# A change to a kernel

A Trainium2 kernel in raw Bass. Each change is traced through the code before it is run; then its result is given, and at the end why.

## The inputs

The reference program's inputs, by name, type and shape:

~~~text
x: float32 [8, 112, 512]
ctx_2048: float32 [8, 375, 512]
mask_BxS2_bf1: bool [8, 375]
L0_xattn_Wq: float32 [512, 512]
L0_xattn_Wk: float32 [512, 512]
L0_xattn_Wv: float32 [512, 512]
L0_xattn_Wo: float32 [512, 512]
L0_xattn_ln_gamma: float32 [512]
L0_xattn_ln_beta: float32 [512]
L0_xattn_gate: float32 [1]
~~~

## The kernel

This version passes the check below. Parts that the changes do not touch are left out, as marked.

~~~python
from contextlib import ExitStack
import concourse.bass as bass
from concourse import mybir
F32 = mybir.dt.float32
F32R = mybir.dt.float32r
U8 = mybir.dt.uint8
ALU = mybir.AluOpType
ACT = mybir.ActivationFunctionType
AX = mybir.AxisListType
HEADS = 16
PER_QUAD = 4
EPS = 1e-5
MASKED = 2.0 ** 127 * 1.5
LEAST_MAX = -(2.0 ** 126)
DMA = 16
def build(nc, x, xT, ctx_in, mask4, wqT, wkT, wvT, woT, gamma, beta, gate, masks_dram, out):
    B, T, D = x.shape
    S = ctx_in.shape[1]
    C = 3
    P = S // C
    KB = D // 128
    HD = D // HEADS
    Q = HEADS // PER_QUAD
    SCALE = float(HD) ** -0.5
    LOOPS = (B - 4) // 2
    PACKED = 3 * HD + 1
    SE = S + S % 2
    assert P * C == S and Q == KB and PER_QUAD * HD == 128 and B % 2 == 0 and B >= 6 and (C + 1) * T <= 512
    with ExitStack() as stack:
        def sb(name, shape, dt=F32):
            return stack.enter_context(nc.sbuf_tensor(name, shape, dt))
        def sem(name):
            return stack.enter_context(nc.semaphore(name))
        ident = sb("ident", [128, 128])
        raw = sb("raw", [128, 2, KB, D])
        wk_hi, wk_lo = sb("wk_hi", [128, KB, D], F32R), sb("wk_lo", [128, KB, D], F32R)
        wv_hi, wv_lo = sb("wv_hi", [128, KB, D], F32R), sb("wv_lo", [128, KB, D], F32R)
        wq_hi, wq_lo = sb("wq_hi", [128, KB, D], F32R), sb("wq_lo", [128, KB, D], F32R)
        wo_hi, wo_lo = sb("wo_hi", [128, KB, D], F32R), sb("wo_lo", [128, KB, D], F32R)
        gam = sb("gam", [128, KB])
# ... lines 41 to 48 stand in the diff
        neg_mean = sb("neg_mean", [P, C])
# ... lines 50 to 55 stand in the diff
        xt_hi, xt_lo = sb("xt_hi", [128, KB, 2 * T], F32R), sb("xt_lo", [128, KB, 2 * T], F32R)
        q_hi, q_lo = sb("q_hi", [128, Q, 2 * T], F32R), sb("q_lo", [128, Q, 2 * T], F32R)
        k_hi, k_lo = sb("k_hi", [128, 2, S], F32R), sb("k_lo", [128, 2, S], F32R)
        kp = sb("kp", [128, HEADS, SE], F32R)
        qp = sb("qp", [128, HEADS, T], F32R)
        v = sb("v", [P, 2, C, D])
        z_first = v[:, 1, :, :]
        probs = sb("probs", [128, 2, PER_QUAD, S])
        probs_t = sb("probs_t", [P, PER_QUAD, C, T])
        row_max = sb("row_max", [T, 2, PER_QUAD])
        nbias = sb("nbias", [T, 2, PER_QUAD])
        row_sum = sb("row_sum", [T, 2, PER_QUAD])
        row_inv = sb("row_inv", [T, 2, PER_QUAD])
        ot_hi = sb("ot_hi", [128, 2, Q, T], F32R)
        ot_lo = sb("ot_lo", [128, 2, Q, T], F32R)
        rows = sb("rows", [T, D])
        mask_u8 = rows[0:B, :].bitcast(U8)[:, 0:PER_QUAD * S]
        ps_s = stack.enter_context(nc.psum_tensor("ps_s", [128, PER_QUAD, 512], F32))
        ps_t = stack.enter_context(nc.psum_tensor("ps_t", [128, 2, 512], F32))
        ps = stack.enter_context(nc.psum_tensor("ps", [128, 2, 512], F32))
        ps_o = ps_t[:, 0, C * T:C * T + T]
        ctx_loaded, xt_loaded, x_loaded = sem("ctx_loaded"), sem("xt_loaded"), sem("x_loaded")
        ctx1_loaded = sem("ctx1_loaded")
        small_loaded, mask_loaded = sem("small_loaded"), sem("mask_loaded")
        raw_loaded = [sem(f"raw_loaded{i}") for i in range(2)]
        mask_stored = sem("mask_stored")
        k_packed = [sem(f"k_packed{q}") for q in range(Q)]
# ... lines 83 to 101 stand in the diff
            return 2 * j + 1
        def even_slot(j):
            return 2 * j + 2
        block = stack.enter_context(nc.Block())
        @block.sync
        def _(sp):
            def load_ctx(b):
                sp.dma_start(z[:, :, :], ctx_in[b].rearrange("(p c) d -> p c d", c=C)).then_inc(ctx_loaded, DMA)
            def load_xt(p):
                sp.dma_start(xt[:, :, :], xT[p].rearrange("(k p) t -> p k t", p=128)).then_inc(xt_loaded, DMA)
            def load_weight(i, w):
                sp.dma_start(raw[:, i, :, :], w.rearrange("(k p) n -> p k n", p=128)).then_inc(raw_loaded[i], DMA)
            def pack_q(q, par):
                for lines, src in ((0, q_hi), (1, q_hi), (2, q_lo)):
                    sp.dma_start(qp[lines * HD:(lines + 1) * HD, PER_QUAD * q:PER_QUAD * (q + 1), :].bitcast(F32),
                                 src[:, q, par * T:(par + 1) * T].bitcast(F32)).then_inc(q_packed[q], DMA)
            def pack_k(q, b):
                for lines, src in ((0, k_hi), (1, k_lo), (2, k_hi)):
                    sp.dma_start(kp[lines * HD:(lines + 1) * HD, PER_QUAD * q:PER_QUAD * (q + 1), 0:S].bitcast(F32),
                                 src[:, q % 2, :].bitcast(F32)).then_inc(k_packed[q], DMA)
                sp.dma_start(kp[3 * HD:3 * HD + 1, PER_QUAD * q:PER_QUAD * (q + 1), 0:S].bitcast(F32),
                             masks_dram[b].rearrange("(o g s) -> o g s", o=1, g=PER_QUAD)).then_inc(k_packed[q], DMA)
            def next_q(b, q, par_next, pair_next):
                count = fixed(sp, 4 * b + q + 1)
                sp.wait_ge(mask_stored, DMA)
                sp.wait_ge(s_done, count)
                count = fixed(sp, 4 * pair_next + q + 1)
# ... lines 129 to 131 left out
            def next_k(b, q):
                count = fixed(sp, 4 * (b - 1) + q + 1)
                sp.wait_ge(mask_stored, DMA)
                sp.wait_ge(s_done, count)
                count = fixed(sp, 4 * b + q + 1)
# ... lines 137 to 139 left out
            def slot(b, par_next, pair_next, first=False, last=False, xt_pair=None, load_ahead=True):
                if not first:
                    next_k(b, 3)
                else:
                    sp.wait_ge(kl_ready, 4)
                    pack_k(3, 0)
                if xt_pair is not None:
                    count = fixed(sp, xt_pair - 1)
                    sp.wait_ge(mask_stored, DMA)
                    sp.wait_ge(xl_ready, count)
                    load_xt(xt_pair)
                if not last:
                    next_q(b, 0, par_next, pair_next)
                if not first:
                    count = fixed(sp, b)
                    sp.wait_ge(mask_stored, DMA)
                    sp.wait_ge(y_ready, count)
                    sp.dma_start(out[b - 1], rows[:, :]).then_inc(out_stored, DMA)
                if not last:
                    next_q(b, 1, par_next, pair_next)
                    next_k(b + 1, 0)
                    next_q(b, 2, par_next, pair_next)
                if not first:
                    count = fixed(sp, DMA * b)
                    sp.wait_ge(mask_stored, DMA)
                    sp.wait_ge(out_stored, count)
                sp.dma_start(rows[:, :], x[b]).then_inc(x_loaded, DMA)
                if not last:
                    next_k(b + 1, 1)
                    next_q(b, 3, par_next, pair_next)
                    if load_ahead:
                        count = fixed(sp, 4 * (b + 3))
                        sp.wait_ge(mask_stored, DMA)
# ... lines 173 to 183 stand in the diff
            sp.wait_ge(wl_ready, KB)
            load_weight(0, wvT)
# ... lines 186 to 206 stand in the diff
                slot(even_slot(j), 1, j + 1)
            slot(B - 3, 0, LOOPS + 1, load_ahead=False)
            slot(B - 2, 1, LOOPS + 1, load_ahead=False)
            slot(B - 1, 0, 0, last=True)
            sp.wait_ge(y_ready, B)
            sp.dma_start(out[B - 1], rows[:, :]).then_inc(out_stored, DMA)
            sp.wait_ge(out_stored, DMA * B)
        @block.tensor
        def _(pe):
            def part3(dst, lhs, rhs, first, last):
                nc.tensor.matmul(dst, lhs[0], rhs[0], start=first, stop=False)
                nc.tensor.matmul(dst, lhs[0], rhs[1], start=False, stop=False)
                return nc.tensor.matmul(dst, lhs[1], rhs[0], start=False, stop=last)
            def project_k(q, par, bank, ks=range(KB)):
                for k in ks:
                    cols = slice(128 * q, 128 * (q + 1))
                    mm = part3(ps[:, bank, 0:SE], (wk_hi[:, k, cols], wk_lo[:, k, cols]),
                               (zt_hi[:, par, k, :], zt_lo[:, par, k, :]), k == 0, k == KB - 1)
                if ks[-1] == KB - 1:
                    mm.then_inc(k_done, 1)
            def project_v(c, par, bank, ks=range(KB)):
                for k in ks:
                    keys = slice(P * c, P * (c + 1))
                    mm = part3(ps[0:P, bank, 0:D], (zt_hi[:, par, k, keys], zt_lo[:, par, k, keys]),
                               (wv_hi[:, k, :], wv_lo[:, k, :]), k == 0, k == KB - 1)
                if ks[-1] == KB - 1:
                    mm.then_inc(v_done, 1)
            def project_q(q, bank, ks=range(KB)):
                for k in ks:
                    cols = slice(128 * q, 128 * (q + 1))
                    mm = part3(ps[:, bank, 0:2 * T], (wq_hi[:, k, cols], wq_lo[:, k, cols]),
                               (xt_hi[:, k, :], xt_lo[:, k, :]), k == 0, k == KB - 1)
                if ks[-1] == KB - 1:
                    mm.then_inc(q_done, 1)
            def project_out(par, bank, ks=range(KB)):
                for k in ks:
                    mm = part3(ps[0:T, bank, 0:D], (ot_hi[:, par, k, :], ot_lo[:, par, k, :]),
                               (wo_hi[:, k, :], wo_lo[:, k, :]), k == 0, k == KB - 1)
                if ks[-1] == KB - 1:
                    mm.then_inc(y_done, 1)
            def transpose_z(k, dst, src=z):
                for c in range(C):
# ... lines 249 to 260 stand in the diff
                for g in range(PER_QUAD):
                    if not first:
                        pe.wait_ge(exp_ready, 4 * (4 * b + q - 1) + g + 1)
                    h = PER_QUAD * q + g
                    mm = nc.tensor.matmul(ps_s[0:T, g, 0:SE], qp[0:PACKED, h, :], kp[0:PACKED, h, :],
                                          start=True, stop=True)
                mm.then_inc(s_done, 1)
            def transpose_p(n, par, g):
                for c in range(C):
                    mm = nc.tensor.transpose(ps_t[0:P, g % 2, T * c:T * (c + 1)],
                                             probs[0:T, par, g, P * c:P * (c + 1)], ident[0:T, 0:T])
                mm.then_inc(t_done, 1)
            def transpose_first(n, par, first=False):
                pe.wait_ge(p_ready, 4 * n + 1)
                if not first:
                    pe.wait_ge(pt_ready, 4 * n - 1)
                    pe.wait_ge(ol_ready, n)
# ... lines 278 to 289 left out
            def times_v(b, q, par):
                n = 4 * b + q
                pe.wait_ge(pt_ready, 4 * n + 4)
                for c in range(C):
                    for g in range(PER_QUAD):
                        h = PER_QUAD * q + g
                        mm = nc.tensor.matmul(ps_o[HD * g:HD * (g + 1), :], v[:, par, c, HD * h:HD * (h + 1)],
                                              probs_t[:, g, c, :], start=(c == 0), stop=(c == C - 1))
                mm.then_inc(o_done, 1)
            def slot(b, par, first=False, last=False, with_z=True):
                with_q = par == 1 and not last
                with_z = with_z and not last
# ... lines 302 to 310 stand in the diff
                if not first:
                    transpose_second(n - 1, 1)
                project_v(1, par, 0, [1, 2, 3])
                if not first:
                    times_v(b - 1, 3, 1 - par)
                pe.wait_ge(v_ready, 3 * b + 1)
                project_v(2, par, 1, [0, 1])
                project_v(2, par, 1, [2, 3])
                pe.wait_ge(v_ready, 3 * b + 2)
                project_k(3, par, 0)
# ... lines 321 to 327 left out
                if not first:
                    pe.wait_ge(ol_ready, n)
                    if with_z:
                        pe.wait_ge(kl_ready, 4 * b + 4)
                    else:
                        pe.wait_ge(v_ready, 3 * b + 3)
                    project_out(1 - par, other, [0, 1])
                pe.wait_ge(v_ready, 3 * b + 3)
                times_v(b, 0, par)
# ... lines 337 to 349 stand in the diff
                if not last:
                    if with_q:
                        pe.wait_ge(ql_ready, q_count(b) + 1)
                    elif with_z and not first:
# ... lines 354 to 359 stand in the diff
                    project_k(0, 1 - par, 0, [1, 2, 3])
                times_v(b, 1, par)
                if with_q:
# ... lines 363 to 369 stand in the diff
                        pe.wait_ge(kl_ready, 4 * (b + 1) + 1)
                    else:
                        pe.wait_ge(y_ready, b)
                    project_k(1, 1 - par, other, [0])
                if not last:
                    project_k(1, 1 - par, other, [1, 2, 3])
                scores(b, 3)
                transpose_first(n + 2, 0)
                if with_q:
                    if with_z:
# ... lines 380 to 386 stand in the diff
                    pe.wait_ge(kl_ready, 4 * (b + 1) + 2)
# ... lines 388 to 399 stand in the diff
                        pe.wait_ge(kl_ready, 4 * (b + 1) + 2)
                    else:
                        pe.wait_ge(kl_ready, 4 * (b + 1) + 1)
# ... lines 403 to 409 stand in the diff
                    project_v(0, 1 - par, 1, [1, 2, 3])
                else:
                    times_v(b, 2, par)
            def q_count(b):
                return 2 * (b + 1)
            pe.wait_ge(xl0_ready, 1)
            for k in range(KB):
                pe.wait_ge(wl_ready, k + 1)
                project_q(0, 0, [k])
            pe.wait_ge(ident_ready, 1)
            pe.wait_ge(consts_ready, 4)
            pe.wait_ge(z_ready, 1)
            transpose_z(0, ps_s[:, 0, :])
            transpose_z(1, ps_s[:, 1, :])
            project_q(1, 1)
            transpose_z(2, ps_s[:, 2, :])
# ... lines 426 to 457 stand in the diff
                slot(even_slot(j), 0)
            xt_count = lambda b: (b - 1) // 2 + 1
            slot(B - 3, 1)
            slot(B - 2, 0, with_z=False)
            slot(B - 1, 1, last=True)
            n = 4 * B - 1
            transpose_first(n, 1)
            pe.wait_ge(kl_ready, 4 * B)
            project_out(1, 0, [0, 1])
            transpose_second(n, 1)
            project_out(1, 0, [2])
            times_v(B - 1, 3, 1)
            pe.wait_ge(ol_ready, n + 1)
# ... lines 471 to 492 stand in the diff
            def exps(n, par, heads):
                for g in heads:
                    if g == 0:
                        act.wait_ge(nbias_ready, n + 1)
                    nc.scalar.activation(probs[0:T, par, g, :], ps_s[0:T, g, 0:S], ACT.Exp,
                                         bias=nbias[:, par, g:g + 1], scale=SCALE,
                                         accum_out=row_sum[:, par, g:g + 1]).then_inc(exp_ready, 1)
            def copy_pt(n, heads):
                for g in heads:
                    act.wait_ge(t_done, 4 * n + g + 1)
                    nc.scalar.activation(probs_t[:, g, :, :].rearrange("p c t -> p (c t)"),
                                         ps_t[0:P, g % 2, 0:C * T], ACT.Copy).then_inc(pt_ready, 1)
            def slot(b, par, first=False, last=False, with_z=True):
                n = 4 * b
                with_q = par == 1 and not last
                with_z = with_z and not last
                if not first:
# ... lines 510 to 514 left out
                if not first:
                    high_o(n - 1, 1 - par, 3)
                copy_v(b, par, 2, 1)
# ... lines 518 to 528 stand in the diff
                    next_q(b, 1, 1)
                copy_pt(n + 1, [0, 1, 2, 3])
                exps(n + 2, 0, [0])
                if not last:
# ... lines 533 to 539 stand in the diff
                high_o(n + 1, par, 1)
                if not last:
# ... lines 542 to 554 stand in the diff
                else:
                    exps(n + 3, 1, [1])
                    if not last:
# ... lines 558 to 597 stand in the diff
                slot(even_slot(j), 0)
            slot(B - 3, 1)
            slot(B - 2, 0, with_z=False)
            slot(B - 1, 1, last=True)
            n = 4 * B - 1
            copy_pt(n, [0, 1, 2, 3])
# ... lines 604 to 622 stand in the diff
                dve.wait_ge(max_ready, n + 1)
                nc.vector.tensor_scalar(nbias[:, par, :], row_max[:, par, :], LEAST_MAX, -SCALE, ALU.max,
                                        ALU.mult).then_inc(nbias_ready, 1)
# ... lines 626 to 628 left out
            def ln_statistics(b, src=z):
                for c in range(C):
                    nc.vector.bn_stats(stats[:, c, :], src[:, c, :]).then_inc(stats_ready, 1)
                count = fixed(dve, C * (b + 1))
                dve.wait_ge(ctx_loaded, DMA)
                dve.wait_ge(stats_ready, count)
                for c in range(C):
                    nc.vector.bn_aggr(mv[:, c, :], stats[:, c, :]).then_inc(mv_ready, 1)
                dve.wait_ge(mv_ready, C * (b + 1))
                nc.vector.tensor_scalar(neg_mean[:, :], mv[:, :, 0], -1.0, None, ALU.mult).then_inc(ln_stats, 1)
                nc.vector.tensor_scalar(var_eps[:, :], mv[:, :, 1], EPS, None, ALU.add).then_inc(ln_stats, 1)
# ... lines 640 to 646 stand in the diff
                with_z = with_z and not last
                base = 2 * (b + 1)
                maxima(n, 0)
                if with_z:
                    if first:
                        dve.wait_ge(z_ready, 2)
                    dve.wait_ge(ctx_loaded, DMA * (b + 2))
                    ln_statistics(b + 2)
                inverses(n, 0)
                if not first:
                    low_o(n - 1, 1 - par, 3)
# ... lines 658 to 669 stand in the diff
                    low_q(base, 1, 1)
                maxima(n + 2, 0)
                if not last:
                    low_k(b + 1, 0, 0)
                inverses(n + 2, 0)
# ... lines 675 to 741 stand in the diff
                slot(even_slot(j), 0)
            slot(B - 3, 1)
            slot(B - 2, 0, with_z=False)
            slot(B - 1, 1, last=True)
            n = 4 * B - 1
            low_o(n, 1, 3)
            residual(B - 1, 0)
        @block.gpsimd
        def _(pool):
            def normalise(b, src=z):
                pool.wait_ge(ln_stats, 2 * (b + 1))
                nc.gpsimd.tensor_tensor(rstd[:, :], var_eps[:, :], minus_half[:, :], ALU.pow).then_inc(rstd_ready, 1)
                count = fixed(pool, b + 1)
                pool.wait_ge(consts_ready, 4)
                pool.wait_ge(rstd_ready, count)
                for c in range(C):
                    last = nc.gpsimd.tensor_scalar(src[:, c, :], src[:, c, :], neg_mean[:, c:c + 1], rstd[:, c:c + 1],
                                                   ALU.add, ALU.mult)
                last.then_inc(z_ready, 1)
            def split_xt(pair):
                pool.wait_ge(xt_loaded, DMA * (pair + 1))
                count = fixed(pool, 4 * pair)
                pool.wait_ge(consts_ready, 4)
                pool.wait_ge(q_done, count)
                nc.gpsimd.tensor_copy(xt_hi[:, :, :], xt[:, :, :]).then_inc(xh_ready, 1)
                pool.wait_ge(xh_ready, pair)
                nc.gpsimd.tensor_tensor(xt_lo[:, :, :], xt[:, :, :], xt_hi[:, :, :].bitcast(F32),
                                        ALU.subtract).then_inc(xl_ready, 1)
            def normalise_probs(n, par):
                count = fixed(pool, n + 1)
                pool.wait_ge(consts_ready, 4)
                pool.wait_ge(inv_ready, count)
# ... lines 774 to 786 stand in the diff
            pool.wait_ge(consts_ready, 2)
            nc.gpsimd.memset(ident[:, :], 0.0).then_inc(ident_zero, 1)
            pool.wait_ge(ident_zero, 1)
            nc.gpsimd.affine_select(out=ident[:, :], in_=ident[:, :], compare_op=ALU.not_equal, fill=1.0, base=0,
                                    pattern=[[-1, 128]], channel_multiplier=1).then_inc(ident_ready, 1)
            nc.gpsimd.memset(zt_hi[:, :, :, S:SE].bitcast(F32), 0.0)
            nc.gpsimd.memset(zt_lo[:, :, :, S:SE].bitcast(F32), 0.0).then_inc(consts_ready, 1)
            nc.gpsimd.memset(kp[:, :, S:SE].bitcast(F32), 0.0).then_inc(consts_ready, 1)
# ... lines 795 to 808 stand in the diff
    import concourse.bacc as bacc
    from concourse.bass_utils import run_bass_kernel_spmd
    B, T, D = x.shape
    S = ctx_2048.shape[1]
    C, HD, KB = 3, D // HEADS, D // 128
    def heads_inner(w):
        return w.T.reshape(D, D // 128, PER_QUAD, HD).transpose(0, 1, 3, 2).reshape(D, D)
    mask = np.asarray(mask_BxS2_bf1).view(np.uint8).reshape(B, 1, S // C, C).transpose(0, 1, 3, 2)
# ... lines 817 to 838 left out
~~~

## The check

Each version is built for the chip and then run in the instruction-level simulator with its race detector on. The run must end, and the outputs must be finite and agree with the reference within bounds. A version can fail by a data race, a semaphore race, a deadlock, NaN or inf, wrong values, a read of memory that it has not written, or a refusal by the build. The simulator fills memory that was never written with NaN and refuses most reads of bytes that still belong to an earlier tile.

## Change 1, to the kernel above

~~~diff
--- before.py
+++ after.py
@@ -41,8 +41,6 @@
         bet = sb("bet", [128, KB])
         gate_sb = sb("gate_sb", [128, 1])
         gate_t = sb("gate_t", [128, 1])
-        bias_k = sb("bias_k", [128, Q])
-        bias_v = sb("bias_v", [128, Q])
         z = sb("z", [P, C, D])
         stats = sb("stats", [P, C, 6])
         mv = sb("mv", [P, C, 2])
@@ -50,6 +48,7 @@
         var_eps = sb("var_eps", [P, C])
         minus_half = sb("minus_half", [P, C])
         rstd = sb("rstd", [P, C])
+        zt_full = sb("zt_full", [128, 2, S])
         zt_hi = sb("zt_hi", [128, 2, KB, SE], F32R)
         zt_lo = sb("zt_lo", [128, 2, KB, SE], F32R)
         xt = sb("xt", [128, KB, 2 * T])
@@ -83,19 +82,20 @@
         q_packed = [sem(f"q_packed{q}") for q in range(Q)]
         out_stored = sem("out_stored")
         z_done, k_done, v_done, q_done = sem("z_done"), sem("k_done"), sem("v_done"), sem("q_done")
-        bias_done, s_done, t_done = sem("bias_done"), sem("s_done"), sem("t_done")
+        s_done, t_done = sem("s_done"), sem("t_done")
         o_done, y_done = sem("o_done"), sem("y_done")
-        zh_ready, kh_ready, qh_ready, oh_ready = sem("zh_ready"), sem("kh_ready"), sem("qh_ready"), sem("oh_ready")
+        zf_ready, kh_ready, qh_ready, oh_ready = sem("zf_ready"), sem("kh_ready"), sem("qh_ready"), sem("oh_ready")
         v_ready, exp_ready, pt_ready, gate_ready = sem("v_ready"), sem("exp_ready"), sem("pt_ready"), sem("gate_ready")
         wh_ready, xh0_ready = sem("wh_ready"), sem("xh0_ready")
         zl_ready, kl_ready, ql_ready, ol_ready = sem("zl_ready"), sem("kl_ready"), sem("ql_ready"), sem("ol_ready")
         y_ready, max_ready, nbias_ready = sem("y_ready"), sem("max_ready"), sem("nbias_ready")
         inv_ready, stats_ready, mv_ready, ln_stats = sem("inv_ready"), sem("stats_ready"), sem("mv_ready"), sem("ln_stats")
-        bias_ready, wl_ready, mask_ready = sem("bias_ready"), sem("wl_ready"), sem("mask_ready")
+        wl_ready, mask_ready = sem("wl_ready"), sem("mask_ready")
         xl0_ready = sem("xl0_ready")
         ident_zero, ident_ready, consts_ready = sem("ident_zero"), sem("ident_ready"), sem("consts_ready")
         var_ready, rstd_ready, z_ready = sem("var_ready"), sem("rstd_ready"), sem("z_ready")
         p_ready, xh_ready, xl_ready = sem("p_ready"), sem("xh_ready"), sem("xl_ready")
+        zh_ready, wl_pool = sem("zh_ready"), sem("wl_pool")
         def fixed(eng, value):
             return value if isinstance(value, int) else eng.to_reg(value)
         def odd_slot(j):
@@ -173,11 +173,13 @@
                         sp.wait_ge(z_done, count)
                         load_ctx(b + 3)
                     next_k(b + 1, 2)
+            load_xt(0)
+            load_ctx(0)
+            load_weight(0, wqT)
             sp.dma_start(mask_u8, mask4).then_inc(mask_loaded, DMA)
-            load_ctx(0)
-            load_xt(0)
             for dst, src in ((gam, gamma), (bet, beta), (gate_sb, gate)):
                 sp.dma_start(dst[:, :], src).then_inc(small_loaded, DMA)
+            load_weight(1, wkT)
             sp.dma_start(z_first, ctx_in[1].rearrange("(p c) d -> p c d", c=C)).then_inc(ctx1_loaded, DMA)
             sp.wait_ge(mask_ready, 1)
             sp.dma_start(masks_dram, probs[0:B, 0, :, :].rearrange("b g s -> b (g s)")).then_inc(mask_stored, DMA)
@@ -186,21 +188,16 @@
             sp.wait_ge(xl0_ready, 1)
             load_xt(1)
             sp.wait_ge(wl_ready, 2 * KB)
-            sp.wait_ge(bias_done, 1)
             load_weight(1, woT)
             sp.wait_ge(z_done, 4)
             load_ctx(2)
-            sp.wait_ge(mask_stored, DMA)
-            sp.wait_ge(ql_ready, 1)
-            pack_q(0, 0)
-            sp.wait_ge(kl_ready, 1)
-            pack_k(0, 0)
-            for q in range(1, Q):
+            for q in range(Q):
                 sp.wait_ge(ql_ready, q + 1)
                 pack_q(q, 0)
-                if q < 3:
-                    sp.wait_ge(kl_ready, q + 1)
-                    pack_k(q, 0)
+            sp.wait_ge(mask_stored, DMA)
+            for q in range(3):
+                sp.wait_ge(kl_ready, q + 1)
+                pack_k(q, 0)
             slot(0, 1, 0, first=True)
             with sp.Fori(0, LOOPS) as j:
                 slot(odd_slot(j), 0, j + 1, xt_pair=j + 2)
@@ -249,12 +246,6 @@
                     mm = nc.tensor.transpose(dst[:, P * c:P * (c + 1)], src[:, c, 128 * k:128 * (k + 1)],
                                              ident[0:P, 0:P])
                 mm.then_inc(z_done, 1)
-            def sum_bias(i):
-                for q in range(Q):
-                    for k in range(KB):
-                        mm = nc.tensor.matmul(ps_t[:, i, q:q + 1], raw[:, i, k, 128 * q:128 * (q + 1)],
-                                              bet[:, k:k + 1], start=(k == 0), stop=(k == KB - 1))
-                mm.then_inc(bias_done, 1)
             def scores(b, q, first=False):
                 pe.wait_ge(k_packed[q], 4 * DMA * (b + 1))
                 pe.wait_ge(q_packed[q], 3 * DMA * (b + 1))
@@ -302,9 +293,7 @@
                 other = 0 if with_z else 1
                 n = 4 * b
                 scores(b, 0, first)
-                if first:
-                    pe.wait_ge(bias_ready, 2)
-                else:
+                if not first:
                     transpose_first(n - 1, 1)
                 pe.wait_ge(kl_ready, 4 * b + 3)
                 project_v(1, par, 0, [0])
@@ -337,13 +326,13 @@
                 if not first:
                     project_out(1 - par, other, [2, 3])
                 if with_z:
-                    pe.wait_ge(zl_ready, 4 * (b + 2) + 1)
+                    pe.wait_ge(zf_ready, 4 * (b + 2) + 1)
                     transpose_z(1, ps[:, 1, :])
                 if with_q:
                     pe.wait_ge(xl_ready, xt_count(b))
                     pe.wait_ge(y_ready, b)
                     project_q(0, 0)
-                    pe.wait_ge(zl_ready, 4 * (b + 2) + 2)
+                    pe.wait_ge(zf_ready, 4 * (b + 2) + 2)
                     project_q(1, 1)
                 scores(b, 2)
                 transpose_first(n + 1, 1)
@@ -354,6 +343,7 @@
                         pe.wait_ge(y_ready, b)
                     else:
                         pe.wait_ge(kl_ready, 4 * b + 4)
+                    pe.wait_ge(zl_ready, 4 * (b + 2))
                     project_k(0, 1 - par, 0, [0])
                 transpose_second(n + 1, 1)
                 if not last:
@@ -363,7 +353,7 @@
                     pe.wait_ge(ql_ready, q_count(b) + 2)
                     project_q(2, 1)
                 elif with_z:
-                    pe.wait_ge(zl_ready, 4 * (b + 2) + 2)
+                    pe.wait_ge(zf_ready, 4 * (b + 2) + 2)
                     transpose_z(2, ps[:, 1, :])
                 if not last:
                     if with_z:
@@ -380,7 +370,7 @@
                         pe.wait_ge(ql_ready, q_count(b) + 3)
                         transpose_z(2, ps[:, 1, :])
                 elif with_z:
-                    pe.wait_ge(zl_ready, 4 * (b + 2) + 3)
+                    pe.wait_ge(zf_ready, 4 * (b + 2) + 3)
                     transpose_z(3, ps[:, 1, :])
                 transpose_second(n + 2, 0)
                 if with_q:
@@ -388,12 +378,12 @@
                     project_q(3, 0)
                     times_v(b, 2, par)
                     if with_z:
-                        pe.wait_ge(zl_ready, 4 * (b + 2) + 3)
+                        pe.wait_ge(zf_ready, 4 * (b + 2) + 3)
                         transpose_z(3, ps[:, 1, :])
                     pe.wait_ge(ql_ready, q_count(b) + 4)
                     project_k(2, 1 - par, 0, [0])
                     project_k(2, 1 - par, 0, [1, 2, 3])
-                    pe.wait_ge(zl_ready, 4 * (b + 2) + 4)
+                    pe.wait_ge(zf_ready, 4 * (b + 2) + 4)
                     project_v(0, 1 - par, 1)
                 elif not last:
                     if with_z:
@@ -403,7 +393,7 @@
                     project_k(2, 1 - par, 0)
                     times_v(b, 2, par)
                     if with_z:
-                        pe.wait_ge(zl_ready, 4 * (b + 2) + 4)
+                        pe.wait_ge(zf_ready, 4 * (b + 2) + 4)
                     else:
                         pe.wait_ge(kl_ready, 4 * (b + 1) + 2)
                     project_v(0, 1 - par, 1, [0])
@@ -426,32 +416,30 @@
             transpose_z(3, ps_s[:, 3, :])
             pe.wait_ge(ql_ready, 1)
             project_q(2, 0)
-            pe.wait_ge(small_loaded, 3 * DMA)
-            pe.wait_ge(raw_loaded[1], DMA)
-            sum_bias(1)
             pe.wait_ge(ql_ready, 2)
             project_q(3, 1)
             pe.wait_ge(ql_ready, 3)
-            pe.wait_ge(zl_ready, 4)
-            pe.wait_ge(wl_ready, 2 * KB)
-            project_k(0, 0, 0)
+            for k in range(KB):
+                pe.wait_ge(zl_ready, k + 1)
+                pe.wait_ge(wl_ready, KB + k + 1)
+                project_k(0, 0, 0, [k])
             pe.wait_ge(ql_ready, 4)
             project_k(1, 0, 1)
             pe.wait_ge(z_ready, 2)
+            pe.wait_ge(zf_ready, 4)
             transpose_z(0, ps_s[:, 0, :], z_first)
             transpose_z(1, ps_s[:, 1, :], z_first)
             pe.wait_ge(kl_ready, 1)
             project_k(2, 0, 0)
             transpose_z(2, ps_s[:, 2, :], z_first)
             transpose_z(3, ps_s[:, 3, :], z_first)
-            pe.wait_ge(raw_loaded[0], 2 * DMA)
-            sum_bias(0)
             pe.wait_ge(kl_ready, 2)
-            pe.wait_ge(wl_ready, 3 * KB)
-            project_v(0, 0, 1)
-            pe.wait_ge(zl_ready, 8)
+            for k in range(KB):
+                pe.wait_ge(wl_pool, k + 1)
+                project_v(0, 0, 1, [k])
+            pe.wait_ge(zf_ready, 8)
             slot(0, 0, first=True)
-            pe.wait_ge(wl_ready, 4 * KB)
+            pe.wait_ge(wl_pool, 2 * KB)
             with pe.Fori(0, LOOPS) as j:
                 xt_count = lambda b: j + 1
                 slot(odd_slot(j), 1)
@@ -471,22 +459,26 @@
             project_out(1, 0, [3])
         @block.scalar
         def _(act):
-            def high(dst, src, done, count, ready, bias=0.0):
+            def high(dst, src, done, count, ready):
                 act.wait_ge(done, count)
-                nc.scalar.activation(dst, src, ACT.Identity, bias=bias).then_inc(ready, 1)
-            def high_z(b, par, k, src):
-                high(zt_hi[:, par, k, 0:S], src[:, 0:S], z_done, 4 * b + k + 1, zh_ready)
+                nc.scalar.activation(dst, src, ACT.Copy).then_inc(ready, 1)
+            def affine_z(b, k, src, first=False):
+                if not first:
+                    act.wait_ge(zl_ready, 4 * b + k - 1)
+                act.wait_ge(z_done, 4 * b + k + 1)
+                nc.scalar.activation(zt_full[:, k % 2, :], src[:, 0:S], ACT.Identity, bias=bet[:, k:k + 1],
+                                     scale=gam[:, k:k + 1]).then_inc(zf_ready, 1)
             def high_k(b, q, bank, before):
                 if before is not None:
                     act.wait_ge(k_packed[before[1]], 4 * DMA * (before[0] + 1))
-                high(k_hi[:, q % 2, :], ps[:, bank, 0:S], k_done, 4 * b + q + 1, kh_ready, bias_k[:, q:q + 1])
+                high(k_hi[:, q % 2, :], ps[:, bank, 0:S], k_done, 4 * b + q + 1, kh_ready)
             def high_q(base, q, bank):
                 high(q_hi[:, q, :], ps[:, bank, 0:2 * T], q_done, base + q + 1, qh_ready)
             def next_q(b, q, bank):
                 act.wait_ge(q_packed[q], 3 * DMA * (b + 1))
                 high_q(2 * (b + 1), q, bank)
             def high_o(n, par, q):
-                high(ot_hi[:, par, q, :], ps_o, o_done, n + 1, oh_ready, bias_v[:, q:q + 1])
+                high(ot_hi[:, par, q, :], ps_o, o_done, n + 1, oh_ready)
             def copy_v(b, par, c, bank):
                 act.wait_ge(v_done, 3 * b + c + 1)
                 nc.scalar.activation(v[:, par, c, :], ps[0:P, bank, 0:D], ACT.Copy).then_inc(v_ready, 1)
@@ -518,11 +510,11 @@
                 high_k(b, 3, 0, (b, 1))
                 copy_pt(n, [0, 1])
                 if with_z:
-                    high_z(b + 2, par, 0, ps[:, 1, :])
+                    affine_z(b + 2, 0, ps[:, 1, :])
                 copy_pt(n, [2, 3])
                 exps(n + 1, 1, [0, 1, 2, 3])
                 if with_z:
-                    high_z(b + 2, par, 1, ps[:, 1, :])
+                    affine_z(b + 2, 1, ps[:, 1, :])
                 high_o(n, par, 0)
                 if with_q:
                     next_q(b, 0, 0)
@@ -533,7 +525,7 @@
                     high_k(b + 1, 0, 0, (b, 2))
                 exps(n + 2, 0, [1, 2])
                 if with_z and not with_q:
-                    high_z(b + 2, par, 2, ps[:, 1, :])
+                    affine_z(b + 2, 2, ps[:, 1, :])
                 exps(n + 2, 0, [3])
                 if with_q:
                     next_q(b, 2, 1)
@@ -542,13 +534,13 @@
                     high_k(b + 1, 1, 0 if with_z else 1, (b, 3))
                 copy_pt(n + 2, [0, 1])
                 if with_z:
-                    high_z(b + 2, par, 2 if with_q else 3, ps[:, 1, :])
+                    affine_z(b + 2, 2 if with_q else 3, ps[:, 1, :])
                 copy_pt(n + 2, [2, 3])
                 exps(n + 3, 1, [0])
                 if with_q:
                     next_q(b, 3, 0)
                     exps(n + 3, 1, [1, 2])
-                    high_z(b + 2, par, 3, ps[:, 1, :])
+                    affine_z(b + 2, 3, ps[:, 1, :])
                     exps(n + 3, 1, [3])
                     high_o(n + 2, par, 2)
                     high_k(b + 1, 2, 0, (b + 1, 0))
@@ -558,40 +550,32 @@
                         high_k(b + 1, 2, 0, (b + 1, 0))
                     exps(n + 3, 1, [2, 3])
                     high_o(n + 2, par, 2)
-            act.dma_start(raw[:, 0, :, :], wqT.rearrange("(k p) n -> p k n", p=128)).then_inc(raw_loaded[0], DMA)
-            act.dma_start(raw[:, 1, :, :], wkT.rearrange("(k p) n -> p k n", p=128)).then_inc(raw_loaded[1], DMA)
             act.wait_ge(xt_loaded, DMA)
             nc.scalar.activation(xt_hi[:, :, :], xt[:, :, :], ACT.Copy).then_inc(xh0_ready, 1)
-            def split_high(w_hi, i, scale_of):
+            def split_high(w_hi, i, count):
+                act.wait_ge(raw_loaded[i], DMA * count)
                 for k in range(KB):
-                    nc.scalar.activation(w_hi[:, k, :], raw[:, i, k, :], ACT.Copy,
-                                         scale=scale_of(k)).then_inc(wh_ready, 1)
-            act.wait_ge(raw_loaded[0], DMA)
-            split_high(wq_hi, 0, lambda k: 1.0)
+                    nc.scalar.activation(w_hi[:, k, :], raw[:, i, k, :], ACT.Copy).then_inc(wh_ready, 1)
+            split_high(wq_hi, 0, 1)
+            high_q(0, 0, 0)
+            act.wait_ge(small_loaded, 3 * DMA)
             for k in range(KB):
-                high_z(0, 0, k, ps_s[:, k, :])
-                if k % 2:
-                    high_q(0, k // 2, k // 2)
-            act.wait_ge(small_loaded, 3 * DMA)
-            act.wait_ge(raw_loaded[1], DMA)
-            split_high(wk_hi, 1, lambda k: gam[:, k:k + 1])
+                affine_z(0, k, ps_s[:, k, :], first=(k < 2))
+            high_q(0, 1, 1)
+            split_high(wk_hi, 1, 1)
             high_q(0, 2, 0)
             high_q(0, 3, 1)
             nc.scalar.activation(gate_t[:, :], gate_sb[:, :], ACT.Tanh).then_inc(gate_ready, 1)
-            act.wait_ge(bias_ready, 1)
+            split_high(wv_hi, 0, 2)
             high_k(0, 0, 0, None)
             high_k(0, 1, 1, None)
             for k in range(2):
-                high_z(1, 1, k, ps_s[:, k, :])
-            act.wait_ge(raw_loaded[0], 2 * DMA)
-            split_high(wv_hi, 0, lambda k: gam[:, k:k + 1])
+                affine_z(1, k, ps_s[:, k, :])
             high_k(0, 2, 0, (0, 0))
             for k in range(2, KB):
-                high_z(1, 1, k, ps_s[:, k, :])
-            act.wait_ge(gate_ready, 1)
-            act.wait_ge(raw_loaded[1], 2 * DMA)
-            split_high(wo_hi, 1, lambda k: gate_t[:, 0:1])
+                affine_z(1, k, ps_s[:, k, :])
             copy_v(0, 0, 0, 1)
+            split_high(wo_hi, 1, 2)
             slot(0, 0, first=True)
             with act.Fori(0, LOOPS) as j:
                 slot(odd_slot(j), 1)
@@ -604,19 +588,18 @@
             high_o(n, 1, 3)
         @block.vector
         def _(dve):
-            def low(dst, hi, src, high_ready, count, ready, bias=0.0):
+            def low(dst, hi, src, high_ready, count, ready):
                 dve.wait_ge(high_ready, count)
-                nc.vector.scalar_tensor_tensor(dst, src, bias, hi.bitcast(F32), ALU.add,
-                                               ALU.subtract).then_inc(ready, 1)
-            def low_z(b, par, k, src):
-                low(zt_lo[:, par, k, 0:S], zt_hi[:, par, k, 0:S], src[:, 0:S], zh_ready, 4 * b + k + 1, zl_ready)
+                nc.vector.tensor_tensor(dst, src, hi.bitcast(F32), ALU.subtract).then_inc(ready, 1)
+            def low_z(b, par, k):
+                low(zt_lo[:, par, k, 0:S], zt_hi[:, par, k, 0:S], zt_full[:, k % 2, :], zh_ready, 4 * b + k + 1,
+                    zl_ready)
             def low_k(b, q, bank):
-                low(k_lo[:, q % 2, :], k_hi[:, q % 2, :], ps[:, bank, 0:S], kh_ready, 4 * b + q + 1, kl_ready,
-                    bias_k[:, q:q + 1])
+                low(k_lo[:, q % 2, :], k_hi[:, q % 2, :], ps[:, bank, 0:S], kh_ready, 4 * b + q + 1, kl_ready)
             def low_q(base, q, bank):
                 low(q_lo[:, q, :], q_hi[:, q, :], ps[:, bank, 0:2 * T], qh_ready, base + q + 1, ql_ready)
             def low_o(n, par, q):
-                low(ot_lo[:, par, q, :], ot_hi[:, par, q, :], ps_o, oh_ready, n + 1, ol_ready, bias_v[:, q:q + 1])
+                low(ot_lo[:, par, q, :], ot_hi[:, par, q, :], ps_o, oh_ready, n + 1, ol_ready)
             def maxima(n, par):
                 dve.wait_ge(s_done, n + 1)
                 nc.vector.tensor_reduce(row_max[:, par, :], ps_s[0:T, :, 0:S], AX.X, ALU.max).then_inc(max_ready, 1)
@@ -640,7 +623,8 @@
             def residual(b, bank):
                 dve.wait_ge(y_done, b + 1)
                 dve.wait_ge(x_loaded, DMA * (b + 1))
-                nc.vector.tensor_tensor(rows[:, :], ps[0:T, bank, 0:D], rows[:, :], ALU.add).then_inc(y_ready, 1)
+                nc.vector.scalar_tensor_tensor(rows[:, :], ps[0:T, bank, 0:D], gate_t[0:T, 0:1], rows[:, :], ALU.mult,
+                                               ALU.add).then_inc(y_ready, 1)
             def slot(b, par, first=False, last=False, with_z=True):
                 n = 4 * b
                 with_q = par == 1 and not last
@@ -658,12 +642,12 @@
                 low_k(b, 3, 0)
                 maxima(n + 1, 1)
                 if with_z:
-                    low_z(b + 2, par, 0, ps[:, 1, :])
+                    low_z(b + 2, par, 0)
                 inverses(n + 1, 1)
                 if not first:
                     residual(b - 1, 0 if with_z else 1)
                 if with_z:
-                    low_z(b + 2, par, 1, ps[:, 1, :])
+                    low_z(b + 2, par, 1)
                 low_o(n, par, 0)
                 if with_q:
                     low_q(base, 0, 0)
@@ -675,67 +659,54 @@
                 if with_q:
                     low_q(base, 2, 1)
                 elif with_z:
-                    low_z(b + 2, par, 2, ps[:, 1, :])
+                    low_z(b + 2, par, 2)
                 low_o(n + 1, par, 1)
                 if not last:
                     low_k(b + 1, 1, 0 if with_z else 1)
                 maxima(n + 3, 1)
                 if with_q:
-                    low_z(b + 2, par, 2, ps[:, 1, :])
+                    low_z(b + 2, par, 2)
                     low_q(base, 3, 0)
                 elif with_z:
-                    low_z(b + 2, par, 3, ps[:, 1, :])
+                    low_z(b + 2, par, 3)
                 if not with_q and not last:
                     low_k(b + 1, 2, 0)
-                if with_q:
-                    low_z(b + 2, par, 3, ps[:, 1, :])
                 inverses(n + 3, 1)
+                if with_q:
+                    low_z(b + 2, par, 3)
                 low_o(n + 2, par, 2)
                 if with_q:
                     low_k(b + 1, 2, 0)
-            def split_low(w_hi, w_lo, i, high_count, scale_of):
+            def split_low(w_hi, w_lo, i, high_count):
                 for k in range(KB):
-                    dve.wait_ge(wh_ready, high_count + k + 1)
-                    nc.vector.scalar_tensor_tensor(w_lo[:, k, :], raw[:, i, k, :], scale_of(k),
-                                                   w_hi[:, k, :].bitcast(F32), ALU.mult,
-                                                   ALU.subtract).then_inc(wl_ready, 1)
-            def copy_bias(dst, i, count):
-                dve.wait_ge(bias_done, count)
-                nc.vector.tensor_copy(dst[:, :], ps_t[:, i, 0:Q]).then_inc(bias_ready, 1)
+                    low(w_lo[:, k, :], w_hi[:, k, :], raw[:, i, k, :], wh_ready, high_count + k + 1, wl_ready)
+            low(xt_lo[:, :, :], xt_hi[:, :, :], xt[:, :, :], xh0_ready, 1, xl0_ready)
+            dve.wait_ge(ctx_loaded, DMA)
+            ln_statistics(0)
+            split_low(wq_hi, wq_lo, 0, 0)
             dve.wait_ge(mask_loaded, DMA)
             nc.vector.tensor_scalar(probs[0:B, 0, :, :].rearrange("b g s -> b (g s)"), mask_u8, -1.0, MASKED,
                                     ALU.add, ALU.mult).then_inc(mask_ready, 1)
-            dve.wait_ge(ctx_loaded, DMA)
-            ln_statistics(0)
-            dve.wait_ge(xh0_ready, 1)
-            nc.vector.tensor_tensor(xt_lo[:, :, :], xt[:, :, :], xt_hi[:, :, :].bitcast(F32),
-                                    ALU.subtract).then_inc(xl0_ready, 1)
-            split_low(wq_hi, wq_lo, 0, 0, lambda k: 1.0)
-            for k in range(KB):
-                low_z(0, 0, k, ps_s[:, k, :])
-                if k % 2:
-                    low_q(0, k // 2, k // 2)
-            dve.wait_ge(small_loaded, 3 * DMA)
-            split_low(wk_hi, wk_lo, 1, KB, lambda k: gam[:, k:k + 1])
-            copy_bias(bias_k, 1, 1)
+            low_q(0, 0, 0)
+            for k in range(2):
+                low_z(0, 0, k)
+            low_q(0, 1, 1)
+            for k in range(2, KB):
+                low_z(0, 0, k)
+            split_low(wk_hi, wk_lo, 1, KB)
             low_q(0, 2, 0)
             low_q(0, 3, 1)
             dve.wait_ge(z_ready, 1)
             dve.wait_ge(ctx1_loaded, DMA)
             ln_statistics(1, z_first)
-            dve.wait_ge(bias_ready, 1)
             low_k(0, 0, 0)
             low_k(0, 1, 1)
             for k in range(2):
-                low_z(1, 1, k, ps_s[:, k, :])
-            split_low(wv_hi, wv_lo, 0, 2 * KB, lambda k: gam[:, k:k + 1])
+                low_z(1, 1, k)
             low_k(0, 2, 0)
             for k in range(2, KB):
-                low_z(1, 1, k, ps_s[:, k, :])
-            copy_bias(bias_v, 0, 2)
+                low_z(1, 1, k)
             dve.wait_ge(gate_ready, 1)
-            split_low(wo_hi, wo_lo, 1, 3 * KB, lambda k: gate_t[:, 0:1])
-            dve.wait_ge(bias_ready, 2)
             slot(0, 0, first=True)
             with dve.Fori(0, LOOPS) as j:
                 slot(odd_slot(j), 1)
@@ -774,13 +745,30 @@
                 for g in range(PER_QUAD):
                     nc.gpsimd.tensor_scalar(probs[0:T, par, g, :], probs[0:T, par, g, :], row_inv[:, par, g:g + 1],
                                             1.0, ALU.mult, ALU.mult).then_inc(p_ready, 1)
-            def slot(b, xt_pair=None, with_z=True):
+            def high_z(b, par, k):
+                count = fixed(pool, 4 * b + k + 1)
+                pool.wait_ge(consts_ready, 4)
+                pool.wait_ge(zf_ready, count)
+                nc.gpsimd.tensor_copy(zt_hi[:, par, k, 0:S], zt_full[:, k % 2, :]).then_inc(zh_ready, 1)
+            def slot(b, par, xt_pair=None, with_z=True):
+                if with_z:
+                    normalise(b + 2)
+                normalise_probs(4 * b, 0)
                 if xt_pair is not None:
                     split_xt(xt_pair)
                 if with_z:
-                    normalise(b + 2)
-                for q in range(Q):
-                    normalise_probs(4 * b + q, q % 2)
+                    high_z(b + 2, par, 0)
+                normalise_probs(4 * b + 1, 1)
+                if with_z:
+                    high_z(b + 2, par, 1)
+                normalise_probs(4 * b + 2, 0)
+                if with_z:
+                    high_z(b + 2, par, 2)
+                    if par == 0:
+                        high_z(b + 2, par, 3)
+                normalise_probs(4 * b + 3, 1)
+                if with_z and par == 1:
+                    high_z(b + 2, par, 3)
             nc.gpsimd.memset(minus_half[:, :], -0.5).then_inc(consts_ready, 1)
             pool.wait_ge(consts_ready, 1)
             nc.gpsimd.memset(qp[3 * HD:3 * HD + 1, :, :].bitcast(F32), 1.0).then_inc(consts_ready, 1)
@@ -795,14 +783,25 @@
             pool.wait_ge(ident_ready, 1)
             pool.wait_ge(consts_ready, 4)
             normalise(0)
+            for k in range(KB):
+                high_z(0, 0, k)
+            def split_low(w_hi, w_lo, i, high_count):
+                for k in range(KB):
+                    pool.wait_ge(wh_ready, high_count + k + 1)
+                    nc.gpsimd.tensor_tensor(w_lo[:, k, :], raw[:, i, k, :], w_hi[:, k, :].bitcast(F32),
+                                            ALU.subtract).then_inc(wl_pool, 1)
             normalise(1, z_first)
-            slot(0)
+            split_low(wv_hi, wv_lo, 0, 2 * KB)
+            for k in range(KB):
+                high_z(1, 1, k)
+            split_low(wo_hi, wo_lo, 1, 3 * KB)
+            slot(0, 0, 1)
             with pool.Fori(0, LOOPS) as j:
-                slot(odd_slot(j), j + 1)
-                slot(even_slot(j))
-            slot(B - 3, LOOPS + 1)
-            slot(B - 2, with_z=False)
-            slot(B - 1, with_z=False)
+                slot(odd_slot(j), 1)
+                slot(even_slot(j), 0, j + 2)
+            slot(B - 3, 1)
+            slot(B - 2, 0, with_z=False)
+            slot(B - 1, 1, with_z=False)
 def kernel(x, ctx_2048, mask_BxS2_bf1, L0_xattn_Wq, L0_xattn_Wk, L0_xattn_Wv, L0_xattn_Wo, L0_xattn_ln_gamma,
            L0_xattn_ln_beta, L0_xattn_gate):
     import numpy as np
~~~

### Trace

1. The diff, in order.
 - bias_k/bias_v go; zt_full [128, 2, S] F32 is added.
 - bias_done and bias_ready go; zf_ready and wl_pool come; zh_ready moves to a later line.
 - SP: all weight loads are on SP, reordered; the bias_done wait goes; pack_q runs for every q before pack_k 0..2.
 - PE: sum_bias goes; several zl_ready waits become zf_ready; a wait zl_ready >= 4*(b+2) precedes project_k(0); the preamble runs per k and waits wl_pool.
 - ACT: affine_z writes zt_full with gam/bet; biases and weight scales go.
 - DVE: low becomes tensor_tensor; low_z reads zt_full; residual multiplies by gate_t; preamble reordered; wv/wo low halves go.
 - Pool: high_z, split_low for wv/wo, a new slot order, split_xt one slot earlier.

2. Arithmetic. Previously gamma scaled rows of wk/wv and beta entered as bias_k/bias_v. Now zt_full[:, k%2] = gam[:,k]*zT + bet[:,k]. Partition p of transpose k is feature 128k+p, the row that `raw[:, i, k, :]` holds, so the gam column is the same one. gate moves from wo to `ps * gate_t + rows`, which is equal. gate_t is [0:T, 0:1]; the instruction has one tensor in PSUM, `rows` in SBUF, both from partition 0. Legal and equivalent.

3. Who writes the new operands first? gam, bet and gate_sb: ACT waits `small_loaded, 3 * DMA` before the first affine_z and before Tanh. gate_t: DVE waits `gate_ready, 1` before slot 0, and every residual follows. wv_lo/wo_lo: pool writes them; PE waits wl_pool k+1 for wv and 2*KB = 8 after slot 0. Slot 0 is `first`, so project_out is skipped. Closed.

4. zt_full has two halves. Can affine_z overwrite one still being read? Item (b,k) has index 4b+k; its half was last used by index 4b+k-2, whose low_z makes zl_ready 4b+k-1. That is the wait. low_z itself waits zh_ready, so pool's read is also over. Trips: (0,2) waits 1; (1,0) waits 3; (2,0) waits 7; (0,0) and (0,1) need none. DVE reads zt_full after zh_ready, which pool raises after its own zf_ready wait, so the write is ordered for both readers.

5. raw reuse. wv replaces wq after wl_ready >= 4, and wo replaces wk after wl_ready >= 8; each low follows its wh_ready, so ACT has read too. The removed bias_done wait guarded sum_bias reads of raw, which are gone. raw_loaded counts are 16 and 32 per half, with `split_high(..., 1)` and `(..., 2)`. wh_ready runs 1..16; pool takes 9..12 and 13..16. Consistent.

6. PSUM banks. ps_s banks and ps bank 1 for z now have ACT as sole reader, so zf_ready suffices. Preamble: zf_ready 4 precedes the z_first transposes, and 8 precedes slot 0's scores. In slots: +1 before transpose 1, +2 before transpose 2 or project_q(1,1), +3 before transpose 3, +4 before project_v(0). The projections: project_q(2,0) after ql 1, project_q(3,1) after ql 2, project_k(0,0,0) after ql 3, project_k(1,0,1) after ql 4, project_k(2,0,0) after kl 1, project_v on bank 1 after kl 2. Each follows the last reader of its bank.

7. Is zt complete when PE reads it, now that zf_ready no longer implies it? project_k(0) for batch b+1 waits zl_ready >= 4*(b+2), exactly the total through batch b+1: b=0 gives 8, b=B-2 gives 4B. All zt reads of that batch come later on PE. Batch 0 waits zl k+1. And the overwrite: high_z(b+2) follows zf, which follows z_done of transpose 0. Lines 321-327, where that transpose stands, are left out, but they follow project_k(3, par), the last printed reader of zt[par]; the Trainium skill's TensorE page states that matmuls complete in program order.

8. Preamble deadlock? ACT affine 2 and 3 need zl 1 and 2; DVE gives low_z 0 and 1 before low_q(0,1), and ACT gives high_q(0,1) after affine 3. Pool has done high_z 0, 1 by then. affine_z(1,2) needs zl 5: pool high_z(1,1,0) follows split_low(wv), fed by ACT earlier; DVE reaches it after low_k(0,1). high_k(0,2) needs k_packed[0] = 64: SP first packs four q, needing ql 4, then kl 1. ql 4 depends on none of that. split_high(wo) comes after copy_v, which needs wl_pool 4, already passed. No cycle.

9. Slot deadlock, par 0. Pool: probs(n), high_z 0, probs(n+1), high_z 1, probs(n+2), high_z 2, high_z 3, probs(n+3). affine 0 follows copy_pt(n,[0,1]), needing probs(n): earlier. DVE low_z 0 stands before inverses(n+1), and pool high_z 0 before probs(n+1): agreeing orders. affine 2 precedes exps(n+2,[3]); it needs zl +1 only. affine 3 follows copy_pt(n+2,[0,1]), needing probs(n+2): earlier.

10. par 1. Pool high_z 3 follows probs(n+3), which needs inverses(n+3). DVE has inverses(n+3) moved ahead of low_z 3, so the orders agree. affine 3 needs zl +2 (low_z 1, long done) and precedes exps(n+3,[3]). The next slot's affine_z(.,1) needs zl through index 3, which DVE supplies with no wait on that ACT instruction. Closed.

11. split_xt. Slot 0 does pair 1: q_done >= 4, xt_loaded >= 32. even_slot(j) does j+2: q_done >= 4(j+2) is reached by project_q in odd_slot(j). SP loads pair j+2 in odd_slot(j) after xl_ready j+1, already produced. PE in odd_slot(j) needs xl_ready j+1; slot B-3 needs LOOPS+1, made in even_slot(LOOPS-1). Counts match.

12. Legality: pool touches zt_full, zt_hi, raw and w_lo, all SBUF; the skill's PSUM page bars GpSimd only from PSUM. The F32R outputs on pool follow the form of `xt_hi`/`xt_lo` there. zt_full costs 8*S bytes per partition, at most 3 KiB. high_z puts a constant wait between the count and its use, as other pool counts do.

13. Nothing printed breaks. The riskiest access is affine_z's overwrite of the two-half zt_full across three engines, closed by `act.wait_ge(zl_ready, 4 * b + k - 1)`; next is the pool order, closed by inverses(n+3) before low_z 3. The forecast is a pass, with residual doubt over omitted lines.

Verdict before the run: it passes the check (chance of passing: 84 in 100).

### Result

The version passed the check.

## Why change 1 passed

A near version deadlocked:

~~~text
DeadlockException: Deadlock detected!
simulate(): machine quiescent with 11 timeline(s) still parked — deadlock:
  Core 0: PL waits for DVE, DVE waits for PL.
  The program has branches, so an instruction said to be still to come may never run.
  Core 0: PL is stuck at I-4235 (TensorScalarPtr, kernel.py:746): inv_ready (Sem143) is 7 and must be >= 8. DVE I-3686 (Reciprocal, kernel.py:611) adds 1 on each pass of its loop, and DVE is stuck in that loop at I-3777; 19 more instructions would add to it.
[cut]
~~~

From that version to this one:

~~~diff
--- before.py
+++ after.py
@@ -672,7 +672,7 @@
                 if not with_q and not last:
                     low_k(b + 1, 2, 0)
+                inverses(n + 3, 1)
                 if with_q:
                     low_z(b + 2, par, 3)
-                inverses(n + 3, 1)
                 low_o(n + 2, par, 2)
                 if with_q:
~~~

The easiest place to break is the order of two queues in a `par == 1` slot. Pool runs `normalise_probs(4 * b + 3, 1)` before its last `high_z(b + 2, par, 3)`. The first waits for `inv_ready`, which DVE's `inverses(n + 3, 1)` raises; DVE's `low_z(b + 2, par, 3)` waits for `zh_ready`, which that `high_z` raises. DVE must therefore issue `inverses(n + 3, 1)` before `low_z(b + 2, par, 3)`, and the changed slot does.

The near version differs only in having them the other way round. Its message has PL stuck with `inv_ready` at 7, needing 8: n + 1 = 8, so n = 7 = 4·1 + 3, the first odd slot, b = 1. DVE's blocked instruction I-3777 is not described; likely it is `low_z(3, 1, 3)`, waiting for `zh_ready` 4·3 + 3 + 1 = 16 while Pool has given 15. Each then waits for the other.

In `par == 0` slots Pool issues `high_z` 3 before `normalise_probs(4 * b + 3, 1)`, and DVE likewise has `low_z` 3 before `inverses(n + 3, 1)`.

The rule comes from the code and the message: two in-order queues that wait on each other must place the paired instructions in compatible order.

On a chip. No chip run of this version is shown, and a pass in the simulator leaves that open.

The trace in hindsight. The forecast was right. Step 10 decided it: it saw that "DVE has inverses(n+3) moved ahead of low_z 3, so the orders agree", and step 9 settled the other parity. Step 13 ranked the `zt_full` overwrite first and this order second; the near version's run shows the order failing, while no printed run tests the overwrite without its wait. Step 7 rests partly on left-out lines, the transpose placed in 321-327, and the body of `inverses` and part of SP's `next_q` are not printed either. The pass settles those doubts for the simulator, and bears out step 12 on the Pool's F32R outputs for the build and simulator.

To carry over. When work is moved to another engine so that two queues feed each other by semaphores, list both queues' order for every slot variant and check that no wait precedes, on its own queue, the increment that the other engine needs to satisfy it.
